# A change to a kernel

A Trainium2 kernel in raw Bass. Each change is traced through the code before it is run; then its result is given, and at the end why.

## The inputs

From the reference program:

~~~python
kernel_name = 'mk_hybrid_d1_jaxref_r4_9f74d3'
~~~

The reference program's inputs, by name, type and shape:

~~~text
L0_attn_a_x: float32 [4, 1024, 256]
L0_attn_a_Wq: float32 [256, 256]
L0_attn_a_bq: float32 [256]
L0_attn_a_Wk: float32 [256, 256]
L0_attn_a_bk: float32 [256]
L0_attn_a_Wv: float32 [256, 256]
L0_attn_a_bv: float32 [256]
L0_attn_a_Wo: float32 [256, 256]
L0_attn_a_bo: float32 [256]
L0_attn_b_Wqkv: float32 [256, 768]
L0_attn_b_bqkv: float32 [768]
L0_attn_b_Wout: float32 [256, 256]
L0_attn_b_bout: float32 [256]
L0_ffn_router_w: float32 [16, 256]
L0_ffn_router_b: float32 [16]
L0_ffn_w1: float32 [16, 256, 1024]
L0_ffn_b1: float32 [16, 1024]
L0_ffn_w2: float32 [16, 1024, 256]
L0_ffn_b2: float32 [16, 256]
~~~

## The kernel

This version passes the check below. Parts that the changes do not touch are left out, as marked.

~~~python
from contextlib import ExitStack
import concourse.bass as bass
import numpy as np
from concourse import mybir
F32 = mybir.dt.float32
BF16 = mybir.dt.bfloat16
F32R = mybir.dt.float32r
I32 = mybir.dt.int32
ALU = mybir.AluOpType
ACT = mybir.ActivationFunctionType
AX_X = mybir.AxisListType.X
AX_XY = mybir.AxisListType.XY
P = 128
LN_EPS = 1e-5
DEN_EPS = 1e-6
C_IDENT = 0
C_CAUSAL = 128
C_HEAD8 = 256
C_BLOCK = 264
C_KEEP = 536
# ... lines 21 to 24 left out
C_PARITY = 968
# ... lines 26 to 48 left out
def at_least(eng, sem, count):
    if isinstance(count, int) and count <= 0:
        return
    eng.wait_ge(sem, count)
def pipeline(eng, tiles, depth, turn_tiles, step, loop=True):
    def peeled(its):
        for it in its:
            step(it, it % turn_tiles, it // turn_tiles, lambda lag, it=it: 0 <= it - lag < tiles)
    if not loop:
        peeled(range(tiles + depth))
        return
    peeled(range(turn_tiles))
    with eng.Fori(1, tiles // turn_tiles) as turn:
        for u in range(turn_tiles):
            step(turn_tiles * turn + u, u, turn, lambda lag: True)
    peeled(range(tiles, tiles + depth))
# ... lines 65 to 67 left out
    def sb(self, name, shape, dt=F32):
        return self.stack.enter_context(self.nc.sbuf_tensor(name, shape, dt))
    def ps(self, name, shape=(P, 512), dt=F32):
        return self.stack.enter_context(self.nc.psum_tensor(name, list(shape), dt))
    def sem(self, name):
        return self.stack.enter_context(self.nc.semaphore(name))
class Shared:
    def __init__(self, buffers):
        self.buffers, self.made = buffers, {}
    def sem(self, name):
        if name not in self.made:
            self.made[name] = self.buffers.sem(name)
# ... lines 80 to 87 stand in the diff
    with ExitStack() as stack:
        B = Buffers(nc, stack)
        wqk = B.sb("a_wqk", [P, KD, 512])
        wv = B.sb("a_wv", [P, KD, 256])
        wo = B.sb("a_wo", [P, KD, 256])
        routing = Routing(core, B, "a_", 0)
        rw = B.sb("a_rw", [P, KD, 16])
        bias_qk = B.sb("a_bias_qk", [P, 4])
        bias_v = B.sb("a_bias_v", [P, 256])
        bias_o = B.sb("a_bias_o", [P, 256])
        bias_r = B.sb("a_bias_r", [P, 16])
        tick = B.sb("a_tick", [P, 2])
        stats = B.sb("a_stats", [P, 2, 6])
# ... lines 101 to 126 stand in the diff
        zero = B.sb("a_zero", [P, 10 * ROW])
        made = B.sem("a_made")
# ... lines 129 to 155 stand in the diff
        xr_ready = B.sem("a_xr_ready")
        xr_kept = core.xn_kept[0]
        xrT_psum = B.sem("a_xrT_psum")
        xrT_ready = B.sem("a_xrT_ready")
        logits_psum = B.sem("a_logits_psum")
# ... lines 161 to 166 stand in the diff
                def tokens(b):
                    sp.dma_start(x[:, 8 * b:8 * b + 8, :],
                                 x_in[1024 * b:1024 * b + 1024, :].rearrange("(t p) d -> p t d", p=P)).then_inc(x_here, 16)
                tokens(0)
                sp.dma_start(cst[:, :], core.cst_dram).then_inc(loaded, 16)
                for dst, src in ((wqk, wqkT), (wv, wvT), (wo, woT), (rw, rwT)):
                    sp.dma_start(dst[:, :, :], src.rearrange("(k p) n -> p k n", p=P)).then_inc(loaded, 16)
                sp.dma_start(bias_qk[:, :], bqk.rearrange("(g p) -> p g", p=P), allow_slow_non_contiguous=True).then_inc(loaded, 16)
                for dst, src, width in ((bias_v, bv, 256), (bias_o, bo, 256), (bias_r, rb, 16)):
                    sp.dma_start(dst[:, :], src[None, :].to_broadcast([P, width])).then_inc(loaded, 16)
# ... lines 177 to 183 left out
                for slots_dram in core.slots_dram:
                    sp.dma_start(slots_dram[0:slots, :].rearrange("(p a b) d -> p a (b d)", p=P, b=10),
                                 zero[:, :].unsqueeze(1).to_broadcast([P, slots // P // 10, 10 * ROW])).then_inc(core.zeroed, 16)
                for target in core.target:
# ... lines 188 to 237 stand in the diff
                    routing.scatter(pool, i)
                for g in (NG - 2, NG - 1):
                    routing.wait_scattered(pool, g)
            @block.scalar
            def _(act):
# ... lines 243 to 258 stand in the diff
                        at_least(act, phi_ready, i - 1)
                        for g in range(4):
                            act.activation(er[:, q, 0, g, :], b_qk[:, P * g:P * g + P], ACT.Exp, bias=bias_qk[:, g:g + 1])
                        for g in range(4):
                            ins = act.activation(er[:, q, 1, g, :], b_qk[:, P * g:P * g + P], ACT.Relu, bias=bias_qk[:, g:g + 1])
                        ins.then_inc(er_ready, 1)
                    if live(LD):
# ... lines 266 to 277 stand in the diff
                routing.exponentials(act, NG - 1)
# ... lines 279 to 404 stand in the diff
                    dve.bn_stats(st, src).then_inc(chain, 1)
                    at_least(dve, chain, done + 1)
                    dve.memset(tick[:, 1:2], 0.0)
# ... lines 408 to 423 stand in the diff
                    if u == DONE + 1 and k < 4 and live(LE + GT):
                        routing.vector(dve, turn - 1, routing.CHOOSE[8 + k])
                    if u == DONE + 2 and k >= 4 and live(LE + GT + 1):
                        routing.vector(dve, turn - 1, routing.PLACE[k - 4])
                    if u == DONE + 3 and k < 10 and live(LE + GT + 2):
# ... lines 429 to 458 stand in the diff
                        at_least(dve, o_psum, i - 1)
# ... lines 460 to 520 stand in the diff
    PLACE = range(15, 33)
    STEPS = 32
    def __init__(self, core, buffers, name, call):
        B, NT, NE, GT = buffers, core.NT, core.NE, core.GT
        self.core, self.first, self.call = core, NT // GT * call, call
        self.logits = B.sb(name + "r_logits", [P, GT, NE])
# ... lines 527 to 532 left out
        self.ones = B.sb(name + "r_ones", [P, P], BF16)
# ... lines 534 to 543 left out
        sem = core.shared.sem
# ... lines 545 to 548 left out
        self.scattered = [sem(f"r_scattered{odd}") for odd in range(2)]
# ... lines 550 to 554 left out
    def vector(self, dve, g, n, at=None):
        core = self.core
        NE, GT, NT, CAP = core.NE, core.GT, core.NT, core.CAP
# ... lines 558 to 567 left out
        if n <= 11:
            r, part = (0, n) if n <= 6 else (1, n - 6)
            scores = (self.logits if r == 0 else rest)[:, :, :]
# ... lines 571 to 628 left out
        if n == 12:
            dve.wait_ge(self.chain, self.STEPS * (g + self.first) + n)
            dve.tensor_tensor(gap[:, 0, :], top[:, 1, :], top[:, 0, :], ALU.subtract).then_inc(self.chosen, 1)
# ... lines 632 to 634 left out
    def count(self, pe, g, at):
        NE, GT = self.core.NE, self.core.GT
        width = NE * (GT + 1)
        pe.wait_ge(self.chosen, g + self.first + 1)
        pe.matmul(at[:, 0:width], self.strict[:, :], self.hot_pad[:, NE * GT:NE * GT + width], start=True, stop=False)
        for back in range(1, GT + 1):
            ins = pe.matmul(at[:, 0:width], self.ones[:, :], self.hot_pad[:, NE * (GT - back):NE * (GT - back) + width],
                            start=False, stop=(back == GT))
        ins.then_inc(self.counts_psum, 1)
    def wait_counts_taken(self, pe, g):
        pe.wait_ge(self.chain, self.STEPS * (g + self.first) + 14)
    def scatter(self, pool, i):
        core = self.core
        pool.wait_ge(self.chain, self.STEPS * (i // core.GT + self.first + 1))
        for r in range(2):
            pool.indirect_dma_start(
                out=core.slots_dram[self.call][:, :], out_offset=bass.IndirectOffsetOnAxis(ap=self.scatter_at[:, r, i:i + 1], axis=0),
                in_=core.xn[:, i % core.xn.shape[1], :], in_offset=None).then_inc(self.scattered[i // core.GT % 2], 16)
    def wait_scattered(self, pool, g):
        pool.wait_ge(self.scattered[g % 2], 16 * 2 * self.core.GT * (self.first // 2 + g // 2 + 1))
def load_w1(sp, core, w1, b1, e, u):
    loaded = core.shared.sem("e_w1_loaded")
    sp.dma_start(core.w1b[:, :, :], w1[bass.ds(e, 1), :, :].rearrange("o (k p) f -> p (o k) f", p=P)).then_inc(loaded, 16)
    sp.dma_start(core.b1b[:, u, :], b1[bass.ds(e, 1), :, :].rearrange("o p c -> (o p) c")).then_inc(loaded, 16)
def load_w2(sp, core, w2, e):
    loaded = core.shared.sem("e_w2_loaded")
    sp.dma_start(core.w2b[:, :, :], w2[bass.ds(e, 1), :, :].rearrange("o (c p) d -> p (o c) d", p=P)).then_inc(loaded, 16)
def experts(nc, core, w1, b1, w2, b2, name, call):
    NE, CAP = core.NE, core.CAP
    D, F = w1.shape[1], w1.shape[2]
    KD, KF, TS = D // P, F // P, CAP // P
# ... lines 666 to 668 left out
    with ExitStack() as stack:
        B = Buffers(nc, stack)
# ... lines 671 to 689 left out
        psum, bank, cst = core.psum, core.bank, core.cst
# ... lines 691 to 705 left out
        y_psum = core.shared.sem("e_y_psum")
# ... lines 707 to 712 left out
        ident = core.cst[:, C_IDENT:C_IDENT + P]
        T_AFTER = [1, 3, 5]
        T_GROUPS = [(6, [(0, 0, 4)]), (7, [(1, 0, 4)]), (6, [(0, 4, TS - 4), (1, 4, TS - 4)])]
        def turns(eng, depth, step, loop=True):
# ... lines 717 to 725 left out
        with nc.Block() as block:
            @block.sync
            def _(sp):
                def step(it, u, turn, live):
                    if live(0):
# ... lines 731 to 733 left out
                        sp.dma_start(tok[:, u, :, :], core.slots_dram[call][bass.ds(e * CAP, CAP), :].rearrange("(p t) d -> p t d", t=TS)).then_inc(tok_loaded[u], 16)
# ... lines 735 to 738 left out
                        sp.dma_start(b2b[:, u, :], b2[bass.ds(e, 1), :].to_broadcast([P, D])).then_inc(b2_loaded[u], 16)
# ... lines 740 to 770 left out
            def _(pe):
                def transposes(g, u, turn, n):
# ... lines 773 to 776 left out
                    at = 0
# ... lines 778 to 849 left out
            def _(dve):
                def transposed(g, u, n):
# ... lines 852 to 854 left out
                    if len(runs) == 1:
                        at, src = (slice(None), u, k0, slice(P * t0, P * (t0 + m))), bank[b][:, 0:P * m]
                    else:
                        at = (slice(None), u, slice(None), slice(P * t0, P * (t0 + m)))
# ... lines 859 to 904 left out
def nystrom_attention(nc, core, wqkT, wvT, woT, bqk, bv, bo, rwT, rb):
    x, xn_all, cst, NT = core.x, core.xn, core.cst, core.NT
    KD, BT = 2, 8
    NB = NT // BT
    PR = 8
# ... lines 910 to 912 left out
        B = Buffers(nc, stack)
        wqk = B.sb("n_wqk", [P, KD, 512])
        wv = B.sb("n_wv", [P, KD, 256])
        wo = B.sb("n_wo", [P, KD, 256])
        rw = B.sb("n_rw", [P, KD, 16])
        bias_qk = B.sb("n_bias_qk", [P, 4])
        bias_v = B.sb("n_bias_v", [P, 256])
        bias_o = B.sb("n_bias_o", [P, 256])
        bias_r = B.sb("n_bias_r", [P, 16])
# ... lines 922 to 925 left out
        xln = B.sb("n_xln", [P, 2, 256])
        xlnT = B.sb("n_xlnT", [P, 2, KD, P])
# ... lines 928 to 953 left out
        den = B.sb("n_den", [P, 16])
        o = B.sb("n_o", [P, 2, 256])
        oT = B.sb("n_oT", [P, KD, P])
        stats2 = B.sb("n_stats2", [P, 6])
        mv2 = B.sb("n_mv2", [P, 2])
        rstd2 = B.sb("n_rstd2", [P, 1])
        xr = B.sb("n_xr", [P, 2, 256])
        xrT = B.sb("n_xrT", [P, KD, P])
        psum, bank = core.psum, core.bank
        routing = Routing(core, B, "n_", 1)
# ... lines 964 to 969 left out
        S = {name: B.sem("n_" + name) for name in names if name != "xr_kept"}
        S["xr_kept"] = core.xn_kept[1]
        x_here = [B.sem(f"n_x_here{b}") for b in range(NB)]
        ident = cst[:, C_IDENT:C_IDENT + P]
# ... lines 974 to 1076 left out
                        pool.tensor_tensor(rstd2[:, :], mv2[:, 1:2], core.minus_half[:, :], ALU.pow).then_inc(S["r_rstd"], 1)
# ... lines 1078 to 1080 left out
                        pool.tensor_copy(xn_all[:, i % (2 * BT), 0:256], xr[:, step % 2, :]).then_inc(S["xr_kept"], 1)
# ... lines 1082 to 1337 left out
                def variance(src, st, m, chain, done):
                    dve.memset(tick[:, 0:1], 0.0)
                    dve.bn_stats(st, src).then_inc(chain, 1)
                    at_least(dve, chain, done + 1)
                    dve.memset(tick[:, 1:2], 0.0)
                    dve.bn_aggr(m, st).then_inc(chain, 1)
                    at_least(dve, chain, done + 2)
                    dve.tensor_scalar(m[:, 1:2], m[:, 1:2], LN_EPS, None, ALU.add).then_inc(chain, 1)
# ... lines 1346 to 1355 left out
                        dve.tensor_scalar(xln[:, u, :], x[:, i, :], mv[:, 0:1], rstd[:, :], ALU.subtract, ALU.mult).then_inc(S["xln_ready"], 1)
# ... lines 1357 to 1360 left out
                        dve.tensor_tensor(v[:, t, :], bank[6][:, 0:256], bias_v[:, :], ALU.add).then_inc(S["v_ready"], 1)
# ... lines 1362 to 1456 left out
                        dve.tensor_tensor(x[:, i, :], x[:, i, :], bank[5][:, 256:512], ALU.add).then_inc(S["x_chain"], 1)
                        dve.wait_ge(S["x_chain"], 5 * i + 1)
                        dve.tensor_tensor(x[:, i, :], x[:, i, :], bias_o[:, :], ALU.add).then_inc(S["x_chain"], 1)
# ... lines 1460 to 1475 left out
                        dve.tensor_scalar(xr[:, u, :], x[:, i, :], mv2[:, 0:1], rstd2[:, :], ALU.subtract, ALU.mult).then_inc(S["xr_ready"], 1)
# ... lines 1477 to 1479 left out
                        dve.tensor_tensor(routing.logits[:, step - 3, :], bank[6][:, 256:272], bias_r[:, :], ALU.add).then_inc(S["logits_read"], 1)
# ... lines 1481 to 1488 left out
        B = Buffers(nc, stack)
        core = Core()
        core.NT, core.NE, core.CAP, core.GT = 32, 16, 640, 8
        slots, spare = core.NE * core.CAP, 2 * core.NT * P
        core.cst = B.sb("const", [P, C_WIDTH])
        core.cst_dram = a["const"]
        core.minus_half = B.sb("minus_half", [P, 1])
        core.psum = B.ps("psum", [P, 8, 512])
        core.bank = [core.psum[:, i, :] for i in range(8)]
        core.slots_dram = [nc.dram_tensor(f"slots_dram{n}", [slots + spare, ROW], F32, kind="Internal").ap() for n in range(2)]
        core.target = [nc.dram_tensor("x_middle", [P * core.NT + SPARE, 256], F32, kind="Internal").ap(), out]
        core.target_filled = B.sem("target_filled")
        core.xn_kept = [B.sem(f"xn_kept{n}") for n in range(2)]
        core.zeroed = B.sem("zeroed")
        core.first_layer, core.second_layer = (a["w1"], a["b1"]), a["w2"]
        _, D, F = a["w1"].shape
        core.w1b = B.sb("expert_w1", [P, D // P, F])
        core.w2b = B.sb("expert_w2", [P, F // P, D])
        core.b1b = B.sb("expert_b1", [P, 2, F // P])
        core.shared = Shared(B)
# ... lines 1509 to 1554 left out
~~~

## The check

Each version is built for the chip and then run in the instruction-level simulator with its race detector on. The run must end, and the outputs must be finite and agree with the reference within bounds. A version can fail by a data race, a semaphore race, a deadlock, NaN or inf, wrong values, a read of memory that it has not written, or a refusal by the build. The simulator fills memory that was never written with NaN and refuses most reads of bytes that still belong to an earlier tile.

## Change 1, to the kernel above

~~~diff
--- before.py
+++ after.py
@@ -80,8 +80,7 @@
         return self.made[name]
 def linear_attention(nc, core, x_in, wqkT, wvT, woT, bqk, bv, bo, rwT, rb):
     x, xn_all, cst, NT = core.x, core.xn, core.cst, core.NT
-    NH, DH = 16, 16
-    KD = 2
+    KD, PR = 2, 4
     LX, LA, LB, LC, LD, LE = 0, 1, 2, 3, 4, 5
     GT, NG = core.GT, NT // core.GT
     DONE = (GT - 1 + LE) % GT
@@ -101,26 +100,26 @@
         mv = B.sb("a_mv", [P, 2, 2])
         rstd = B.sb("a_rstd", [P, 2])
         xln = B.sb("a_xln", [P, 2, 256])
-        xlnT = B.sb("a_xlnT", [P, 2, KD, P])
+        turned = B.sb("a_turned", [P, 2, 2, KD, P])
         er = B.sb("a_er", [P, 2, 2, 4, P])
         phi = B.sb("a_phi", [P, 2, 4, P])
         qm = B.sb("a_qm", [P, 2, 2, 2, P])
-        vaug = B.sb("a_vaug", [P, 2, NH, DH + 1])
-        ktok = B.sb("a_ktok", [P, 256])
-        sc = B.sb("a_sc", [P, NH, P])
-        state = B.sb("a_state", [P, 2, 136])
-        stmp = B.sb("a_stmp", [P, 272])
-        den = B.sb("a_den", [P, NH])
-        rec = B.sb("a_rec", [P, NH])
-        o = B.sb("a_o", [P, 2, 256])
-        oT = B.sb("a_oT", [P, KD, P])
+        vz = B.sb("a_vz", [P, 2, 2 * PR, 80])
+        ones = B.sb("a_ones", [P, 2, 32])
+        sc = B.sb("a_sc", [P, 2, PR, 2, P])
+        state = B.sb("a_state", [P, KD, 2, 32])
+        den = B.sb("a_den", [P, 256])
+        rec = B.sb("a_rec", [P, 256])
+        oT = B.sb("a_oT", [P, 2, KD, P])
         stats2 = B.sb("a_stats2", [P, 2, 6])
         mv2 = B.sb("a_mv2", [P, 2, 2])
         rstd2 = B.sb("a_rstd2", [P, 2])
         xr = B.sb("a_xr", [P, 2, 256])
         xrT = B.sb("a_xrT", [P, KD, P])
-        b_t, b_qk, b_v, b_s0, b_s1, b_o, b_st, b_c = [core.bank[i] for i in range(8)]
-        b_s = [b_s0, b_s1]
+        b_t, b_qk, b_o, b_st = [core.bank[i] for i in range(4)]
+        b_s = [core.bank[4 + r] for r in range(PR)]
+        s_all = core.psum[:, 4:8, 0:256]
+        b_y, b_v, b_logits, b_counts = b_s[0][:, 256:512], b_s[1][:, 256:512], b_s[2][:, 256:272], b_s[3][:, 256:512]
         loaded = B.sem("a_loaded")
         x_here = B.sem("a_x_here")
         zero_made = B.sem("a_zero_made")
@@ -129,27 +128,22 @@
         ln_chain = B.sem("a_ln_chain")
         ln_rstd = B.sem("a_ln_rstd")
         xln_ready = B.sem("a_xln_ready")
-        xlnT_psum = B.sem("a_xlnT_psum")
-        xlnT_ready = B.sem("a_xlnT_ready")
+        biased = B.sem("a_biased")
+        turned_psum = B.sem("a_turned_psum")
+        turned_ready = B.sem("a_turned_ready")
         qk_psum = B.sem("a_qk_psum")
         v_psum = B.sem("a_v_psum")
         er_ready = B.sem("a_er_ready")
         phi_ready = B.sem("a_phi_ready")
         v_ready = B.sem("a_v_ready")
         qm_ready = B.sem("a_qm_ready")
-        k_psum = B.sem("a_k_psum")
-        ktok_ready = B.sem("a_ktok_ready")
-        s_half = [B.sem(f"a_s{n}_half") for n in range(2)]
-        s_psum = [B.sem(f"a_s{n}_psum") for n in range(2)]
+        s_psum = B.sem("a_s_psum")
         s_ready = B.sem("a_s_ready")
         o_psum = B.sem("a_o_psum")
         o_chain = B.sem("a_o_chain")
         o_ready = B.sem("a_o_ready")
         st_psum = B.sem("a_st_psum")
-        st_chain = B.sem("a_st_chain")
         st_ready = B.sem("a_st_ready")
-        oT_psum = B.sem("a_oT_psum")
-        oT_ready = B.sem("a_oT_ready")
         y_psum = B.sem("a_y_psum")
         x_chain = B.sem("a_x_chain")
         r_rstd = B.sem("a_r_rstd")
@@ -161,6 +155,7 @@
         logits_read = B.sem("a_logits_read")
         ident = cst[:, C_IDENT:C_IDENT + P]
         N_LOADS = 9
+        N_MADE = 4
         with nc.Block() as block:
             @block.sync
             def _(sp):
@@ -188,50 +183,52 @@
                     sp.dma_start(target[P * NT:P * NT + SPARE, :].rearrange("(p t) d -> p t d", t=SPARE // P),
                                  zero[:, 0:SPARE // P * 256].rearrange("p (t d) -> p t d", d=256)).then_inc(core.zeroed, 16)
                 for t in range(0, NT, 4):
-                    sp.wait_ge(x_chain, 5 * (t + 3) + 2)
+                    sp.wait_ge(x_chain, 4 * (t + 3) + 1)
                     sp.dma_start(core.target[0][P * t:P * t + 4 * P, :].rearrange("(t p) d -> p t d", p=P), x[:, t:t + 4, :]).then_inc(core.target_filled, 16)
                 sp.wait_ge(core.target_filled, 16 * (NT // 4))
             @block.gpsimd
             def _(pool):
                 pool.memset(zero[:, :], 0.0).then_inc(zero_made, 1)
                 pool.memset(core.minus_half[:, :], -0.5).then_inc(made, 1)
-                pool.memset(state[:, :, :], 0.0).then_inc(made, 1)
-                pool.memset(vaug[:, :, :, :], 1.0).then_inc(made, 1)
-                pool.wait_ge(made, 3)
+                pool.memset(vz[:, :, :, 0:64], 0.0).then_inc(made, 1)
+                pool.memset(vz[:, :, :, 64:80], 1.0).then_inc(made, 1)
+                for odd in range(2):
+                    for other in range(2):
+                        ins = pool.memset(ones[:, odd, 16 * other:16 * other + 16], float(odd == other))
+                ins.then_inc(made, 1)
+                pool.wait_ge(made, N_MADE)
                 pool.wait_ge(loaded, 16 * N_LOADS)
                 FROM = GT + DONE + 3
                 def step(it, u, turn, live):
                     par = u % 2
+                    if live(LC):
+                        i, q = it - LC, (par + LC) % 2
+                        at_least(pool, x_chain, 4 * i + 4)
+                        pool.tensor_tensor(rstd2[:, q:q + 1], mv2[:, q, 1:2], core.minus_half[:, :], ALU.pow).then_inc(r_rstd, 1)
                     if live(LX):
                         i = it
                         at_least(pool, ln_chain, 3 * i + 3)
                         pool.tensor_tensor(rstd[:, par:par + 1], mv[:, par, 1:2], core.minus_half[:, :], ALU.pow).then_inc(ln_rstd, 1)
+                        pool.wait_ge(xln_ready, i + 1)
+                        pool.tensor_tensor(x[:, i, :], x[:, i, :], bias_o[:, :], ALU.add).then_inc(biased, 1)
+                    if live(LA):
+                        i, q = it - LA, (par + LA) % 2
+                        at_least(pool, phi_ready, i + 1)
+                        at_least(pool, s_psum, 8 * (i - 1))
+                        for half in range(2):
+                            ins = pool.tensor_tensor(qm[:, q, half, :, :], phi[:, q, half:half + 1, :].to_broadcast([P, 2, P]),
+                                                     cst[:, C_PARITY:C_PARITY + 2].unsqueeze(2).to_broadcast([P, 2, P]), ALU.mult)
+                        ins.then_inc(qm_ready, 1)
+                    if live(LC):
+                        i, q = it - LC, (par + LC) % 2
+                        at_least(pool, xr_ready, i + 1)
+                        pool.tensor_copy(xn_all[:, i, 0:256], xr[:, q, :]).then_inc(xr_kept, 1)
                     k = it - FROM
                     if k >= 0:
                         if k == 0:
                             pool.wait_ge(core.zeroed, 16 * 4)
                         pool.wait_ge(xr_kept, k + 1)
                         routing.scatter(pool, k)
-                    if live(LA):
-                        i = it - LA
-                        q = (par + LA) % 2
-                        at_least(pool, phi_ready, i + 1)
-                        for n in range(2):
-                            at_least(pool, s_psum[n], 2 * (i - 1))
-                        for half in range(2):
-                            ins = pool.tensor_tensor(qm[:, q, half, :, :], phi[:, q, half:half + 1, :].to_broadcast([P, 2, P]),
-                                                     cst[:, C_PARITY:C_PARITY + 2].unsqueeze(2).to_broadcast([P, 2, P]), ALU.mult)
-                        ins.then_inc(qm_ready, 1)
-                    if live(LC):
-                        i = it - LC
-                        q = (par + LC) % 2
-                        at_least(pool, x_chain, 5 * i + 5)
-                        pool.tensor_tensor(rstd2[:, q:q + 1], mv2[:, q, 1:2], core.minus_half[:, :], ALU.pow).then_inc(r_rstd, 1)
-                    if live(LC):
-                        i = it - LC
-                        q = (par + LC) % 2
-                        at_least(pool, xr_ready, i + 1)
-                        pool.tensor_copy(xn_all[:, i, 0:256], xr[:, q, :]).then_inc(xr_kept, 1)
                 pipeline(pool, NT, LE, GT, step, loop=False)
                 for i in range(NT + LE - FROM, NT):
                     pool.wait_ge(xr_kept, i + 1)
@@ -243,16 +240,13 @@
                 act.wait_ge(loaded, 16 * N_LOADS)
                 def step(it, u, turn, live):
                     par = u % 2
-                    if live(LA):
-                        i, q = it - LA, (par + LA) % 2
-                        at_least(act, xlnT_psum, i + 1)
-                        at_least(act, v_psum, i - 1)
-                        act.activation(xlnT[:, q, :, :], b_t[:, 0:256].rearrange("p (k t) -> p k t", k=KD), ACT.Copy).then_inc(xlnT_ready, 1)
-                    if live(LC):
-                        i = it - LC
-                        at_least(act, oT_psum, i + 1)
-                        at_least(act, y_psum, i)
-                        act.activation(oT[:, :, :], b_c[:, 0:256].rearrange("p (k t) -> p k t", k=KD), ACT.Copy).then_inc(oT_ready, 1)
+                    if live(LA) or live(LB):
+                        parts = slice(0 if live(LA) else 1, 2 if live(LB) else 1)
+                        at_least(act, turned_psum, it - LA + 1)
+                        at_least(act, v_psum, min(it, NT + LA) - LA - 1 if isinstance(it, int) else it - LA - 1)
+                        at_least(act, st_psum, it - LB - 1)
+                        act.activation(turned[:, par, parts, :, :], b_t[:, :].rearrange("p (n k t) -> p n k t", n=2, k=KD)[:, parts, :, :],
+                                       ACT.Copy).then_inc(turned_ready, 1)
                     if live(LA):
                         i, q = it - LA, (par + LA) % 2
                         at_least(act, qk_psum, i + 1)
@@ -266,12 +260,7 @@
                         i = it - LD
                         at_least(act, xrT_psum, i + 1)
                         at_least(act, logits_psum, i)
-                        act.activation(xrT[:, :, :], b_t[:, 256:512].rearrange("p (k t) -> p k t", k=KD), ACT.Copy).then_inc(xrT_ready, 1)
-                    if live(LB):
-                        i = it - LB
-                        at_least(act, k_psum, i + 1)
-                        at_least(act, st_psum, i)
-                        act.activation(ktok[:, :], b_v[:, 256:512], ACT.Copy).then_inc(ktok_ready, 1)
+                        act.activation(xrT[:, :, :], b_t[:, 0:256].rearrange("p (k t) -> p k t", k=KD), ACT.Copy).then_inc(xrT_ready, 1)
                     if u == DONE + 2 and live(LE + GT + 1):
                         routing.exponentials(act, turn - 1)
                 pipeline(act, NT, LE, GT, step)
@@ -279,126 +268,129 @@
             @block.tensor
             def _(pe):
                 pe.wait_ge(loaded, 16 * N_LOADS)
-                pe.wait_ge(made, 3)
-                def scores(it, par, live, g):
-                    if live(LB):
-                        i, q, half = it - LB, (par + LB) % 2, g // 2
-                        if g == 0:
-                            at_least(pe, qm_ready, i + 1)
-                        if g % 2 == 0:
-                            at_least(pe, s_ready, 4 * i + g)
-                        else:
-                            for n in range(2):
-                                at_least(pe, s_half[n], 2 * i + half + 1)
-                        for n in range(2):
-                            r = 2 * (g % 2) + n
-                            rows32 = slice(32 * r, 32 * r + 32)
-                            pe.matmul(b_s[n][:, 256 * (g % 2):256 * (g % 2) + 256], phi[rows32, q, 2 + half, :], qm[rows32, q, half, :, :],
-                                      start=True, stop=True).then_inc((s_half, s_psum)[g % 2][n], 1)
-                def heads(it, par, live, g):
-                    if live(LB):
-                        i, q = it - LB, (par + LB) % 2
-                        if g == 0:
-                            at_least(pe, st_ready, i)
-                            at_least(pe, o_ready, i)
-                            for half in range(2):
-                                pe.matmul(b_o[:, 136 * half:136 * half + 136], phi[:, q, half, :], state[:, half, :],
-                                          start=(half == 0), stop=False, skip_group_check=True)
-                        at_least(pe, s_ready, 4 * i + g + 1)
-                        for j in range(4):
-                            h = 8 * (g // 2) + 2 * (g % 2) + 4 * (j // 2) + j % 2
-                            ins = pe.matmul(b_o[:, 17 * h:17 * h + 17], sc[:, 4 * g + j, :], vaug[:, q, h, :],
-                                            start=False, stop=(h == NH - 1), skip_group_check=True)
-                        if g == 3:
-                            ins.then_inc(o_psum, 1)
+                pe.wait_ge(made, N_MADE)
+                def scores(i, q, half):
+                    for r in range(PR):
+                        rows32 = slice(32 * r, 32 * r + 32)
+                        pe.matmul(b_s[r][:, 0:256], phi[rows32, q, 2 + half, :], qm[rows32, q, half, :, :],
+                                  start=True, stop=True).then_inc(s_psum, 1)
+                def carried(u, q):
+                    for half in range(2):
+                        for kind in range(2):
+                            at = 256 * kind + P * half
+                            for r in range(PR):
+                                rows32 = slice(32 * r, 32 * r + 32)
+                                pe.matmul(b_o[rows32, at:at + P], state[rows32, half, kind, :], phi[rows32, q, half, :],
+                                          start=(half == 0 and kind == 0), stop=False, skip_group_check=True)
+                def heads(u, q, half):
+                    fresh = (u - LB) % 8 == 0 and half == 0
+                    for odd in range(2):
+                        for kind in range(2):
+                            at = 256 * kind + P * half
+                            for r in range(PR):
+                                mine = vz[:, q, PR * half + r, 32 * odd:32 * odd + 32] if kind == 0 else ones[:, odd, :]
+                                ins = pe.matmul(b_o[32 * r:32 * r + 32, at:at + P], mine, sc[:, half, r, odd, :],
+                                                start=(fresh and odd == 0 and kind == 0), stop=(half == 1 and odd == 1),
+                                                skip_group_check=True)
+                    return ins
                 def step(it, u, turn, live):
                     par = u % 2
-                    if live(LA):
-                        i, q = it - LA, (par + LA) % 2
-                        at_least(pe, xln_ready, i + 1)
-                        at_least(pe, xlnT_ready, i)
+                    if live(LA) or live(LB):
+                        at_least(pe, turned_ready, it - LA)
                         at_least(pe, xrT_ready, it - LD)
-                        for k in range(KD):
-                            ins = pe.transpose(b_t[:, P * k:P * k + P], xln[:, q, P * k:P * k + P], ident)
-                        ins.then_inc(xlnT_psum, 1)
-                    scores(it, par, live, 0)
+                        if live(LA):
+                            i, q = it - LA, (par + LA) % 2
+                            at_least(pe, xln_ready, i + 1)
+                            for k in range(KD):
+                                ins = pe.transpose(b_t[:, P * k:P * k + P], xln[:, q, P * k:P * k + P], ident)
+                        if live(LB):
+                            i, q = it - LB, (par + LB) % 2
+                            at_least(pe, phi_ready, i + 1)
+                            for k in range(KD):
+                                ins = pe.transpose(b_t[:, 256 + P * k:256 + P * k + P], phi[:, q, 2 + k, :], ident)
+                        ins.then_inc(turned_psum, 1)
+                    at_least(pe, s_ready, 2 * min(max(it - LB, 0), NT) if isinstance(it, int) else 2 * (it - LB))
+                    at_least(pe, v_ready, min(it - LA, NT) if isinstance(it, int) else it - LA)
                     if live(LC):
                         i, q = it - LC, (par + LC) % 2
                         at_least(pe, o_ready, i + 1)
-                        at_least(pe, x_chain, 5 * (i - 1) + 1)
+                        at_least(pe, x_chain, 4 * (i - 1) + 1)
                         for k in range(KD):
-                            ins = pe.transpose(b_c[:, P * k:P * k + P], o[:, q, P * k:P * k + P], ident)
-                        ins.then_inc(oT_psum, 1)
-                    scores(it, par, live, 1)
+                            ins = pe.matmul(b_y, oT[:, q, k, :], wo[:, k, :], start=(k == 0), stop=(k == KD - 1))
+                        ins.then_inc(y_psum, 1)
+                    if live(LE):
+                        i = it - LE
+                        at_least(pe, xrT_ready, i + 1)
+                        at_least(pe, logits_read, i)
+                        if u == DONE + 2 and live(LE + GT + 1):
+                            routing.count(pe, turn - 1, b_counts)
+                        for k in range(KD):
+                            ins = pe.matmul(b_logits, xrT[:, k, :], rw[:, k, :], start=(k == 0), stop=(k == KD - 1))
+                        ins.then_inc(logits_psum, 1)
+                    if live(LB):
+                        i, q = it - LB, (par + LB) % 2
+                        at_least(pe, qm_ready, i + 1)
+                        scores(i, q, 0)
                     if live(LA):
                         i, q = it - LA, (par + LA) % 2
-                        at_least(pe, xlnT_ready, i + 1)
+                        at_least(pe, turned_ready, it - LA + 1)
                         at_least(pe, er_ready, i)
                         for g in range(4):
                             for k in range(KD):
-                                ins = pe.matmul(b_qk[:, P * g:P * g + P], wqk[:, k, P * g:P * g + P], xlnT[:, q, k, :],
+                                ins = pe.matmul(b_qk[:, P * g:P * g + P], wqk[:, k, P * g:P * g + P], turned[:, par, 0, k, :],
                                                 start=(k == 0), stop=(k == KD - 1))
                         ins.then_inc(qk_psum, 1)
-                    if live(LE):
-                        i = it - LE
-                        at_least(pe, xrT_ready, i + 1)
-                        at_least(pe, st_ready, min(it, NT + LB) - LB if isinstance(it, int) else it - LB)
-                        at_least(pe, logits_read, i)
+                    if live(LB):
+                        i, q = it - LB, (par + LB) % 2
+                        at_least(pe, o_ready, i)
+                        at_least(pe, st_ready, i)
+                        if (u - LB) % 8 != 0:
+                            carried(u, q)
+                        at_least(pe, s_ready, 2 * i + 1)
+                        if live(LC):
+                            at_least(pe, x_chain, 4 * (it - LC) + 1)
+                        if live(LE):
+                            at_least(pe, logits_read, it - LE + 1)
                         if u == DONE + 2 and live(LE + GT + 1):
-                            routing.count(pe, turn - 1, b_st[:, 288:512])
-                        for k in range(KD):
-                            ins = pe.matmul(b_st[:, 272:288], xrT[:, k, :], rw[:, k, :], start=(k == 0), stop=(k == KD - 1))
-                        ins.then_inc(logits_psum, 1)
-                    heads(it, par, live, 0)
-                    if live(LA):
-                        i, q = it - LA, (par + LA) % 2
-                        at_least(pe, v_ready, i)
-                        at_least(pe, ktok_ready, i - 1)
-                        for k in range(KD):
-                            ins = pe.matmul(b_v[:, 0:256], xlnT[:, q, k, :], wv[:, k, :], start=(k == 0), stop=(k == KD - 1))
-                        ins.then_inc(v_psum, 1)
-                    scores(it, par, live, 2)
-                    heads(it, par, live, 1)
-                    scores(it, par, live, 3)
-                    if live(LC):
-                        i = it - LC
-                        at_least(pe, oT_ready, i + 1)
-                        for k in range(KD):
-                            ins = pe.matmul(b_c[:, 256:512], oT[:, k, :], wo[:, k, :], start=(k == 0), stop=(k == KD - 1))
-                        ins.then_inc(y_psum, 1)
-                    heads(it, par, live, 2)
+                            routing.wait_counts_taken(pe, turn - 1)
+                        scores(i, q, 1)
+                        heads(u, q, 0)
+                        at_least(pe, turned_ready, it - LA + 1)
+                        for half in range(2):
+                            for r in range(PR):
+                                ins = pe.matmul(b_st[32 * r:32 * r + 32, 80 * half:80 * half + 80],
+                                                turned[:, par, 1, half, 32 * r:32 * r + 32], vz[:, q, PR * half + r, :],
+                                                start=((u - LB) % 8 == 0 and half == 0), stop=(half == 1), skip_group_check=True)
+                        ins.then_inc(st_psum, 1)
                     if live(LD):
                         i, q = it - LD, (par + LD) % 2
                         at_least(pe, xr_ready, i + 1)
-                        if live(LA):
-                            at_least(pe, xlnT_ready, it - LA + 1)
+                        if live(LA) or live(LB):
+                            at_least(pe, turned_ready, it - LA + 1)
+                        at_least(pe, xrT_ready, i)
                         for k in range(KD):
-                            ins = pe.transpose(b_t[:, 256 + P * k:256 + P * k + P], xr[:, q, P * k:P * k + P], ident)
+                            ins = pe.transpose(b_t[:, P * k:P * k + P], xr[:, q, P * k:P * k + P], ident)
                         ins.then_inc(xrT_psum, 1)
                     if live(LB):
                         i, q = it - LB, (par + LB) % 2
-                        at_least(pe, v_ready, it - LA + 1 if live(LA) else i + 1)
+                        at_least(pe, s_ready, 2 * i + 2)
+                        heads(u, q, 1).then_inc(o_psum, 1)
+                    if live(LA):
+                        i, q = it - LA, (par + LA) % 2
+                        if not live(LB):
+                            if live(LC):
+                                at_least(pe, x_chain, 4 * (it - LC) + 1)
+                        at_least(pe, v_ready, i)
                         for k in range(KD):
-                            ins = pe.transpose(b_v[:, 256 + P * k:256 + P * k + P], phi[:, q, 2 + k, :], ident)
-                        ins.then_inc(k_psum, 1)
-                    heads(it, par, live, 3)
-                    if live(LB):
-                        i, q = it - LB, (par + LB) % 2
-                        at_least(pe, ktok_ready, i + 1)
-                        at_least(pe, logits_read, it - LE + 1)
-                        if u == DONE + 2 and live(LE + GT + 1):
-                            routing.wait_counts_taken(pe, turn - 1)
-                        for half in range(2):
-                            ins = pe.matmul(b_st[:, 136 * half:136 * half + 136], ktok[:, P * half:P * half + P],
-                                            vaug[:, q, 8 * half:8 * half + 8, :], start=True, stop=True)
-                        ins.then_inc(st_psum, 1)
-                pipeline(pe, NT, LE, GT, step)
+                            ins = pe.matmul(b_v, turned[:, par, 0, k, :], wv[:, k, :], start=(k == 0), stop=(k == KD - 1))
+                        ins.then_inc(v_psum, 1)
+                pipeline(pe, NT, LE, GT, step, loop=False)
                 pe.wait_ge(logits_read, NT)
-                routing.count(pe, NG - 1, b_st[:, 288:512])
+                routing.count(pe, NG - 1, b_counts)
             @block.vector
             def _(dve):
                 dve.wait_ge(loaded, 16 * N_LOADS)
-                dve.wait_ge(made, 3)
+                dve.wait_ge(made, N_MADE)
                 routing.prepare(dve)
                 def variance(src, st, m, chain, done):
                     dve.memset(tick[:, 0:1], 0.0)
@@ -408,16 +400,12 @@
                     dve.bn_aggr(m, st).then_inc(chain, 1)
                     at_least(dve, chain, done + 2)
                     dve.tensor_scalar(m[:, 1:2], m[:, 1:2], LN_EPS, None, ALU.add).then_inc(chain, 1)
-                def mask(it, live, g):
-                    if live(LB):
-                        i = it - LB
-                        at_least(dve, s_psum[g % 2], 2 * i + g // 2 + 1)
-                        at_least(dve, o_psum, i)
-                        dve.tensor_tensor(sc[:, 4 * g:4 * g + 4, :],
-                                          b_s[g % 2][:, :].rearrange("p (h t) -> p h t", h=4),
-                                          cst[:, C_CAUSAL:C_CAUSAL + P].unsqueeze(1).to_broadcast([P, 4, P]),
-                                          ALU.mult).then_inc(s_ready, 1)
-                counts = b_st[:, 288:512]
+                def mask(i, half):
+                    dve.wait_ge(s_psum, 8 * i + 4 * half + 4)
+                    at_least(dve, o_psum, i)
+                    dve.tensor_tensor(sc[:, half, :, :, :], s_all.rearrange("p r (h t) -> p r h t", h=2),
+                                      cst[:, C_CAUSAL:C_CAUSAL + P].unsqueeze(1).unsqueeze(1).to_broadcast([P, PR, 2, P]),
+                                      ALU.mult).then_inc(s_ready, 1)
                 def route(k, u, turn, live):
                     if u == DONE and k >= 4 and live(LE + GT - 1):
                         routing.vector(dve, turn - 1, routing.CHOOSE[k - 4])
@@ -429,30 +417,53 @@
                         routing.vector(dve, turn - 1, routing.PLACE[8 + k])
                 def step(it, u, turn, live):
                     par = u % 2
+                    route(0, u, turn, live)
+                    if live(LB):
+                        mask(it - LB, 0)
+                    route(1, u, turn, live)
+                    if live(LC):
+                        i, q = it - LC, (par + LC) % 2
+                        dve.wait_ge(y_psum, i + 1)
+                        at_least(dve, biased, i + 1)
+                        dve.tensor_tensor(x[:, i, :], x[:, i, :], b_y, ALU.add).then_inc(x_chain, 1)
+                    route(2, u, turn, live)
+                    if live(LE):
+                        i = it - LE
+                        at_least(dve, logits_psum, i + 1)
+                        dve.tensor_tensor(routing.logits[:, (u - LE) % GT, :], b_logits, bias_r[:, :], ALU.add).then_inc(logits_read, 1)
+                    if u == DONE + 2 and live(LE + GT + 1):
+                        for n in routing.TAKE_COUNTS:
+                            routing.vector(dve, turn - 1, n, b_counts)
+                    if u == DONE and live(LE + GT - 1):
+                        dve.wait_ge(logits_read, GT * turn)
+                    route(3, u, turn, live)
+                    if live(LC):
+                        i, q = it - LC, (par + LC) % 2
+                        at_least(dve, x_chain, 4 * i + 1)
+                        variance(x[:, i, :], stats2[:, q, :], mv2[:, q, :], x_chain, 4 * i + 1)
+                    route(4, u, turn, live)
                     if live(LX):
                         if isinstance(it, int) and it in (0, 5):
                             dve.wait_ge(x_here, 16 if it == 0 else 64)
                         variance(x[:, it, :], stats[:, par, :], mv[:, par, :], ln_chain, 3 * it)
-                    route(0, u, turn, live)
-                    mask(it, live, 0)
-                    route(1, u, turn, live)
+                    route(5, u, turn, live)
+                    if live(LB):
+                        mask(it - LB, 1)
+                    route(6, u, turn, live)
                     if live(LX):
                         at_least(dve, ln_rstd, it + 1)
-                        at_least(dve, xlnT_psum, it - 1)
+                        at_least(dve, turned_psum, it - LA)
                         dve.tensor_scalar(xln[:, par, :], x[:, it, :], mv[:, par, 0:1], rstd[:, par:par + 1],
                                           ALU.subtract, ALU.mult).then_inc(xln_ready, 1)
-                    route(2, u, turn, live)
-                    mask(it, live, 1)
-                    route(3, u, turn, live)
-                    if live(LE):
-                        i = it - LE
-                        at_least(dve, logits_psum, i + 1)
-                        dve.tensor_tensor(routing.logits[:, (u - LE) % GT, :], b_st[:, 272:288], bias_r[:, :], ALU.add).then_inc(logits_read, 1)
-                    if u == DONE + 2 and live(LE + GT + 1):
-                        for n in routing.TAKE_COUNTS:
-                            routing.vector(dve, turn - 1, n, counts)
-                    if u == DONE and live(LE + GT - 1):
-                        dve.wait_ge(logits_read, GT * turn)
+                    route(7, u, turn, live)
+                    if live(LC):
+                        i, q = it - LC, (par + LC) % 2
+                        at_least(dve, r_rstd, i + 1)
+                        at_least(dve, xrT_psum, i - 1)
+                        at_least(dve, xr_kept, i - 1)
+                        dve.tensor_scalar(xr[:, q, :], x[:, i, :], mv2[:, q, 0:1], rstd2[:, q:q + 1],
+                                          ALU.subtract, ALU.mult).then_inc(xr_ready, 1)
+                    route(8, u, turn, live)
                     if live(LA):
                         i, q = it - LA, (par + LA) % 2
                         at_least(dve, er_ready, i + 1)
@@ -460,61 +471,38 @@
                         at_least(dve, qm_ready, i - 1)
                         dve.scalar_tensor_tensor(phi[:, q, :, :], er[:, q, 0, :, :], 1.0, er[:, q, 1, :, :],
                                                  ALU.min, ALU.add).then_inc(phi_ready, 1)
-                    route(4, u, turn, live)
+                    route(9, u, turn, live)
+                    if live(LB):
+                        i, q = it - LB, (par + LB) % 2
+                        at_least(dve, o_psum, i + 1)
+                        dve.tensor_scalar(den[:, :], b_o[:, 256:512], DEN_EPS, None, ALU.max).then_inc(o_chain, 1)
+                        at_least(dve, o_chain, 2 * i + 1)
+                        dve.reciprocal(rec[:, :], den[:, :]).then_inc(o_chain, 1)
+                        at_least(dve, o_chain, 2 * i + 2)
+                        at_least(dve, y_psum, i - 1)
+                        dve.tensor_tensor(oT[:, q, :, :].rearrange("p k t -> p (k t)"), b_o[:, 0:256], rec[:, :], ALU.mult).then_inc(o_ready, 1)
+                    route(10, u, turn, live)
                     if live(LA):
                         i, q = it - LA, (par + LA) % 2
                         at_least(dve, v_psum, i + 1)
                         at_least(dve, st_psum, i - 1)
-                        dve.tensor_tensor(vaug[:, q, :, 0:DH], b_v[:, 0:256].rearrange("p (h e) -> p h e", h=NH),
-                                          bias_v[:, :].rearrange("p (h e) -> p h e", h=NH), ALU.add).then_inc(v_ready, 1)
-                    route(5, u, turn, live)
-                    mask(it, live, 2)
-                    route(6, u, turn, live)
-                    mask(it, live, 3)
-                    route(7, u, turn, live)
-                    if live(LC):
-                        i, q = it - LC, (par + LC) % 2
-                        at_least(dve, y_psum, i + 1)
-                        dve.tensor_tensor(x[:, i, :], x[:, i, :], b_c[:, 256:512], ALU.add).then_inc(x_chain, 1)
-                        at_least(dve, x_chain, 5 * i + 1)
-                        dve.tensor_tensor(x[:, i, :], x[:, i, :], bias_o[:, :], ALU.add).then_inc(x_chain, 1)
-                        at_least(dve, x_chain, 5 * i + 2)
-                        variance(x[:, i, :], stats2[:, q, :], mv2[:, q, :], x_chain, 5 * i + 2)
-                    route(8, u, turn, live)
+                        at_least(dve, o_psum, i - 1)
+                        dve.tensor_tensor(vz[:, q, :, 0:64].rearrange("p a (c e) -> p a c e", c=4)[:, :, 0:4:3, :],
+                                          b_v.rearrange("p (a c e) -> p a c e", a=2 * PR, c=2),
+                                          bias_v[:, :].rearrange("p (a c e) -> p a c e", a=2 * PR, c=2), ALU.add).then_inc(v_ready, 1)
                     if live(LB):
-                        i, q = it - LB, (par + LB) % 2
-                        at_least(dve, o_psum, i + 1)
-                        ops = b_o[:, 0:272].rearrange("p (h e) -> p h e", h=NH)
-                        dve.tensor_scalar(den[:, :], ops[:, :, DH], DEN_EPS, None, ALU.max).then_inc(o_chain, 1)
-                        at_least(dve, o_chain, 2 * i + 1)
-                        dve.reciprocal(rec[:, :], den[:, :]).then_inc(o_chain, 1)
-                        at_least(dve, o_chain, 2 * i + 2)
-                        at_least(dve, oT_psum, i - 1)
-                        dve.tensor_tensor(o[:, q, :].rearrange("p (h e) -> p h e", h=NH), ops[:, :, 0:DH],
-                                          rec[:, :].unsqueeze(2).to_broadcast([P, NH, DH]), ALU.mult).then_inc(o_ready, 1)
-                    route(9, u, turn, live)
-                    if live(LB):
-                        i, q = it - LB, (par + LB) % 2
-                        keep = cst[:, bass.ds(i + C_KEEP, 1)]
+                        i = it - LB
                         at_least(dve, st_psum, i + 1)
-                        dve.scalar_tensor_tensor(stmp[:, :], b_st[:, 0:272], keep, cst[:, C_BLOCK:C_BLOCK + 272],
-                                                 ALU.mult, ALU.mult).then_inc(st_chain, 1)
-                        at_least(dve, st_chain, i + 1)
-                        dve.scalar_tensor_tensor(state[:, :, :].rearrange("p a b -> p (a b)"),
-                                                 state[:, :, :].rearrange("p a b -> p (a b)"), keep, stmp[:, :],
-                                                 ALU.mult, ALU.add).then_inc(st_ready, 1)
-                    route(10, u, turn, live)
-                    if live(LC):
-                        i, q = it - LC, (par + LC) % 2
-                        at_least(dve, r_rstd, i + 1)
-                        at_least(dve, xrT_psum, i - 1)
-                        at_least(dve, xr_kept, i - 1)
-                        dve.tensor_scalar(xr[:, q, :], x[:, i, :], mv2[:, q, 0:1], rstd2[:, q:q + 1],
-                                          ALU.subtract, ALU.mult).then_inc(xr_ready, 1)
+                        sums = b_st[:, 0:160].rearrange("p (k c e) -> p k c e", k=KD, e=16)
+                        parity = cst[:, C_PARITY:C_PARITY + 2].unsqueeze(1).unsqueeze(3).to_broadcast([P, KD, 2, 16])
+                        shape = state[:, :, 0, :].rearrange("p k (c e) -> p k c e", c=2)
+                        dve.tensor_tensor(shape, sums[:, :, 0:4:3, :], parity, ALU.mult)
+                        dve.tensor_tensor(state[:, :, 1, :].rearrange("p k (c e) -> p k c e", c=2),
+                                          sums[:, :, 4:5, :].to_broadcast([P, KD, 2, 16]), parity, ALU.mult).then_inc(st_ready, 1)
                     route(11, u, turn, live)
                 pipeline(dve, NT, LE, GT, step)
                 for n in [*routing.CHOOSE[8:], *routing.TAKE_COUNTS, *routing.PLACE]:
-                    routing.vector(dve, NG - 1, n, counts)
+                    routing.vector(dve, NG - 1, n, b_counts)
 class Routing:
     CHOOSE = range(1, 13)
     TAKE_COUNTS = range(13, 15)
~~~

### Trace

1. Diff order. Names: `KD, PR = 2, 4`. SBUF: `turned`, `vz`, `ones`, transposed `oT`, wide `den`/`rec` come in; `xlnT`, `vaug`, `ktok`, `stmp`, `o` go; `sc` and `state` change shape. PSUM: bank 0 `b_t`, 1 `b_qk`, 2 `b_o`, 3 `b_st`, 4 to 7 scores in columns 0:256, with `b_y`, `b_v`, `b_logits`, `b_counts` in the upper halves. Semaphores: `biased`, `turned_*`, one `s_psum`; `x_chain` now 4 per tile; `made` 4. Sync: store threshold. Pool: memsets, bias add, moved scatter. ACT: joint `turned` copy. PE: new order, unrolled. DVE: new order, masks over four banks, running state in PSUM.

2. `made`: `minus_half`, `vz` 0:64, `vz` 64:80 and the last `ones` memset give 4 = `N_MADE`. `x_chain`: y add 1, variance 3. Tile 0 gives 1, then 2, 3, 4; Pool waits 4i+4, PE 4i+1, and the store 4(t+3)+1, when tile t+3 holds y. The bias is already in x, since DVE waits `biased` i+1 before the y add. Counts agree.

3. Does the Pool bias add race x readers? It follows `pool.wait_ge(xln_ready, i + 1)`, the last DVE read of raw x; the next DVE access is the y add behind `biased`. Closed.

4. `turned`. Copies occur at it=1..33, so after step it the count is it. PE at it=10 waits 9, ACT waits `turned_psum` 10. Overwriting parity 0 at it=10 needs readers of it=8: v of tile 7 (`v_psum` 8 = 10-1-1) and st of tile 6 (`st_psum` 7 = 10-2-1). Both match. At it=1 `parts` is 0:1; at it=33 it is 1:2, with v wait min(33,33)-2=31, tile 30. `xln` reuse waits `turned_psum` it-1, the transpose of tile it-2. Closed.

5. Bank 0: xrT now shares columns 0:256. PE waits `turned_ready` it-LA+1 and `xrT_ready` i before those transposes, and the next step starts with `xrT_ready` it-LD. At it=34 no turned copy exists, and step 33 already waited for 33. Closed.

6. Banks 4 to 7: can DVE read `b_y` while PE writes `scores(i, q, 0)` in the same bank? PE has no wait between y and scores 0. DVE, however, runs `mask(it - LB, 0)` first, which waits `s_psum` 8i+4, so scores 0 is complete before `b_y`, `b_logits` or `b_counts` is read. Before scores 1 PE waits `s_ready` 2i+1, `x_chain` 4(it-3)+1, `logits_read` it-4 and, at u=6, `wait_counts_taken`. Closed for it=3..33.

7. Mask reads against later writes in those banks: `b_v` follows the `s_ready` 2i+2 wait; the next step's y, logits and count follow `s_ready` 2(it-2), and `v_ready` it-1 covers the DVE read of bank 5. Tail: at it=34 the thresholds clamp to 64 and 32; no scores follow. Logits at 34..36 wait `logits_read` i. The last count waits `logits_read` 32 and uses bank 7, whose masks are finished. Count width is 16*9=144, inside 256 columns. Closed.

8. Row tiles. The Trainium skill's "PSUM — Partial Sum Buffer" says TensorE writes from different row tiles of one tiling mode into one bank × quadrant collide, and quotes the vendor more widely for a whole bank. `scores` puts row tile r in bank 4+r, so each bank has one. `carried` uses rows 32r and output partitions 32r, all in bank 2: four row tiles in one bank, in four disjoint quadrants. The measured collision does not cover it; the wider vendor sentence would. Each quadrant sees one 32-row tile, then K=128 heads that occupy all rows. Logits (K=128) followed by scores r=2 (row tile 64) in bank 6 likewise mix a full array with a row tile. This leaves a residual risk, not a demonstrated fault.

9. Accumulation bits in bank 2. Tile 0, fresh: odd 0 kind 0 starts for every r, clearing each quadrant; odd 0 kind 1 overwrites; odd 1 adds; half 1 columns are clear and overwrite first, then add. Tile 1: `carried` half 0 kind 0 starts, its other three regions overwrite, and all heads add. Bank 3: tile 0 half 0 starts per r, half 1 overwrites clear bits; tiles 1..7 add; tile 8 restarts. Nothing else touches bank 3. Upper-half groups such as `b_y` k=0, k=1 are issued consecutively, so another start cannot clear them midway. Closed.

10. Values. `vz` slots 0 and 3 hold even and odd heads with zeros between, so columns 32*odd give [v,0] or [0,v]; `ones` does the same for the sum. Output rows 32r with half give feature 128*half+32r, heads 8*half+2r+odd, as `b_v` index a=4*half+r holds. State row parity picks sums slot 0 or 3, and slot 4 gives the key sum. State after tile i-1 feeds tile i, and is skipped for i=0,8,16,24, also preventing a read of unwritten `state`. The removed `C_KEEP` factor's contents are left out; the nystrom part's `BT = 8` and the 1024-row loads fit this period. `oT` by `wo` gives tokens by outputs. Agrees.

11. Buffer reuse. `qm`: `s_psum` 8(i-1) covers tile i-2. `phi`: retained `o_psum` i-1 and `qm_ready` i-1; k transposes, scores and carried precede that `o_psum`. `vz`: `o_psum` and `st_psum` i-1. `sc`: `o_psum` i. `oT`: `y_psum` i-1. `b_o`: `o_ready` i. `state`: `st_psum` i+1 comes after `carried`; `st_ready` sits on the second DVE op, and the engine queue is FIFO. `xr`: `xrT_psum` and `xr_kept` i-1. `rstd2`: Pool earlier waited `xr_ready` for i-2. Closed.

12. Operands. DVE mask has three free dims [4,2,128] with one PSUM input; v has [8,2,16], strides 80,48,1; state has [2,2,16]. "DVE: scalar operands, raw-bit mode, write accounting and state across instructions" gives this form three 3-D patterns, and partitions are counted separately. Pool touches only SBUF. Legal.

13. Cycle of waits? At it=10: PE transposes need xln 9 and phi 8 from DVE step 9; y needs oT 7; scores 0 needs qm 8 from Pool step 9. DVE mask 0, y, logits and variances follow; PE scores 1 then runs; DVE mask 1; Pool supplies both rstd values in its own order (r first, as DVE makes it); xln, xr and phi follow; heads 1 frees den; `b_v` frees v. Pool waits `xln_ready`, `phi_ready`, `xr_ready`, none needing this step's qm. Scatter at it=15 waits PLACE, done by route(9), after phi. Count at it=14 needs n=12, done at u=5. No cycle.

14. Routing order: at u=5 the next group's column 0 is written before route(3), n=12, whose printed line reads `top`; n=9..11 come before the write. Any rest of n=12 is left out. SBUF grows about 3.4 KiB; the total cannot be formed.

15. No fault was met. The riskiest new access is `b_y` read in a bank scores also write, closed by `dve.wait_ge(s_psum, 8 * i + 4 * half + 4)` ahead of it and the `x_chain` wait behind it. Residual risks are diagonal row tiles in bank 2 and space. The forecast is a pass.

Verdict before the run: it passes the check (chance of passing: 82 in 100).

### Result

The version passed the check. It also gave the right result on a Trainium2 chip.

## Why change 1 passed

A near version failed with a data race:

~~~text
PsumBankConflict: PSUM bank conflict (core 0): PE WRITE(psum) and the earlier DVE READ(psum) both use PSUM bank 6, partitions 0-31, and nothing orders them: the earlier instruction is DVE instruction #837 and engine PE is only synchronized with DVE instructions through #833.
Prior Instruction I-5690 : DVE TensorTensor wait:S[a_logits_psum]>=30 out=[dt.float32@a_r_logits_set+80:[[128, 128], [1, 16]]] in=[dt.float32@psum_set+3328:[[4096, 128], [1, 16]], dt.float32@a_bias_r_set:[[16, 128], [1, 16]]] op=AluOpType.add  update:S[a_logits_read]++1
[cut]
~~~

From that version to this one:

~~~diff
--- before.py
+++ after.py
@@ -315,4 +315,5 @@
                         i, q = it - LC, (par + LC) % 2
                         at_least(pe, o_ready, i + 1)
+                        at_least(pe, x_chain, 4 * (i - 1) + 1)
                         for k in range(KD):
                             ins = pe.matmul(b_y, oT[:, q, k, :], wo[:, k, :], start=(k == 0), stop=(k == KD - 1))
@@ -321,4 +322,5 @@
                         i = it - LE
                         at_least(pe, xrT_ready, i + 1)
+                        at_least(pe, logits_read, i)
                         if u == DONE + 2 and live(LE + GT + 1):
                             routing.count(pe, turn - 1, b_counts)
~~~

The upper halves of banks 4 to 7 share those banks with the scores, so every DVE read there needs a wait before PE's next write.

In steps 5 to 33, `at_least(pe, logits_read, it - LE + 1)` before `scores(i, q, 1)` supplies this for the logits. That wait sits under `live(LB)` and stops after it=33, while logits continue to it=36. At it=35 and 36 `at_least(pe, logits_read, i)` carries the order alone.

The near version lacked that line. It also lacked the `x_chain` line, but for y the it=33 wait before scores 1 already requires 121, the same count as the new line at it=34, so that line is not what the message turns on. Its message names the DVE add that waits `a_logits_psum` >= 30. That is tile 29, read at it=34 from offset 3328 = 6*512+256, column 256 of bank 6. Its update makes `logits_read` 30. The PE write is not printed by name. It is likely the tile 30 logits matmul at it=35, where this version waits for `logits_read` 30. At it=34 nothing was missing: the it=33 wait had already required 29.

Ahead of the reads, in steps with scores, `mask(it - LB, 0)` waits `s_psum`, so scores 0 is complete before `b_y`, `b_logits` or `b_counts` is read.

The deciding rule comes from the message and the PSUM skill page: two engines on one bank and quadrant need an order. The page extends this to disjoint columns; the logits write and read here use the same columns, 256:272. The chip run gave the right result.

The trace in hindsight. The forecast was right. Step 7 decided it: "Logits at 34..36 wait `logits_read` i" is the protection whose absence failed nearby. Step 6 rightly limited the scores-side waits to it=3..33. Step 15 ranked `b_y` as riskiest, while the near failure was on `b_logits`. One sentence of step 6 is false as written: between y and scores 0 PE does wait, for `qm_ready` and, when `live(LE)`, for `xrT_ready` and `logits_read`, and in the steps with `routing.count` for `chosen`. None of these orders the `b_y` read, so the step's conclusion stands. The recounted growth is 864 floats, or 3456 bytes, matching step 14. Step 10 left the contents of `C_KEEP` open and inferred the period from `BT = 8` and the 1024-row loads; step 14 left the rest of n=12 and the space total open. The result settles these for this version. The chip result also answers step 8's doubt about diagonal row tiles in bank 2 for this kernel, without making a general rule.

To carry over. When small matmul outputs are moved into PSUM banks shared with a larger stage, check the pipeline's last steps. A wait placed under the larger stage's `live` condition ends with it, so each later write of the small output whose previous read the last such wait does not cover needs its own wait on that read.
